# A change to a kernel

A Trainium2 kernel in Tile for eight cores. Each change is traced through the code before it is run; then its result is given, and at the end why.

## The inputs

From the reference program:

~~~python
kernel_name = 'mk_adj_seq_d1_adj_r2_a7f8b7'
~~~

The reference program's inputs, by name, type and shape, before any split over the cores:

~~~text
x: bfloat16 [8, 1024, 256]
adj: bfloat16 [8, 1024, 1024]
L0_gnn_Wq: bfloat16 [256, 256]
L0_gnn_bq: bfloat16 [256]
L0_gnn_Wk: bfloat16 [256, 256]
L0_gnn_bk: bfloat16 [256]
L0_gnn_Wv: bfloat16 [256, 256]
L0_gnn_bv: bfloat16 [256]
L0_gnn_Wo: bfloat16 [256, 256]
L0_gnn_bo: bfloat16 [256]
L0_gnn_gamma: bfloat16 [256]
L0_gnn_beta: bfloat16 [256]
~~~

## The kernel

This version passes the check below.

~~~python
import math
import concourse.bass as bass
from concourse import mybir
from concourse.libnrt import ArmIdentity, PhysicalAddress, get_dma_mask_from_physical
from concourse.masks import make_identity
BF = mybir.dt.bfloat16
F32 = mybir.dt.float32
AF = mybir.ActivationFunctionType
OP = mybir.AluOpType
N, D, H, DK = 1024, 256, 8, 32
NT = N // 128
CH = [(0, 2), (2, 2), (4, 2), (6, 1), (7, 1)]
SCALE = 1.0 / math.sqrt(DK)
LOGICAL = [ArmIdentity(k, n=128).logical for k in range(128)]
def input_shard_spec():
    b = ("core_a", "core_b", "hbm")
    return {"x": (b, None, None), "adj": (b, None, None)}
def kernel(tc, ins, outs):
    nc = tc.nc
    x, adj, out = ins["x"][:, :, :], ins["adj"][:, :, :], outs[0][:, :, :]
    W = {k: ins["L0_gnn_W" + k][:, :] for k in "qkvo"}
    B = {k: ins["L0_gnn_b" + k][:] for k in "qkvo"}
    with (
        tc.tile_pool(name="const", bufs=1) as cp,
        tc.tile_pool(name="work", bufs=4) as wp,
        tc.tile_pool(name="small", bufs=3) as sp,
        tc.tile_pool(name="ps_s", bufs=3, space=bass.MemoryType.PSUM) as ps_s,
        tc.tile_pool(name="ps_o", bufs=1, space=bass.MemoryType.PSUM) as ps_o,
        tc.tile_pool(name="ps_m", bufs=1, space=bass.MemoryType.PSUM) as ps_m,
    ):
        ident = cp.tile([128, 128], BF, name="ident")
        make_identity(nc, ident[:])
        xr = x[0].rearrange("(p t) d -> p t d", t=NT)
        ar = adj[0].rearrange("(p t) k -> p t k", t=NT)
        xs = [cp.tile([128, 2, D], BF, name=f"xs{i}") for i in range(4)]
        wn = {k: cp.tile([128, 2, D], BF, name=f"wn_{k}") for k in "qkvo"}
        adjn = [cp.tile([128, nt, N], BF, name=f"adjn{c}") for c, (_, nt) in enumerate(CH)]
        b8 = cp.tile([6, 128], BF, name="b8")
        bo = cp.tile([1, D], BF, name="bo")
        gb = cp.tile([128, 2, D], BF, name="gb")
        def load_x(eng, i):
            eng.dma_start(xs[i][:], xr[:, 2 * i : 2 * i + 2, :])
        def load_w(eng, k):
            eng.dma_start(wn[k][:], W[k].rearrange("(a p) d -> p a d", p=128))
        def load_adj(eng, c):
            t0, nt = CH[c]
            eng.dma_start(adjn[c][:], ar[:, t0 : t0 + nt, :])
        load_x(nc.sync, 0)
        load_w(nc.scalar, "k")
        load_w(nc.sync, "q")
        nc.scalar.dma_start(b8[0:2, :], B["q"].rearrange("(g p) -> g p", p=128))
        nc.scalar.dma_start(b8[2:4, :], B["k"].rearrange("(g p) -> g p", p=128))
        load_x(nc.sync, 1)
        load_adj(nc.sync, 0)
        load_w(nc.scalar, "v")
        load_x(nc.sync, 2)
        load_x(nc.sync, 3)
        load_adj(nc.sync, 1)
        nc.gpsimd.dma_start(b8[4:6, :], B["v"].rearrange("(g p) -> g p", p=128))
        load_w(nc.sync, "o")
        nc.gpsimd.dma_start(bo[:], B["o"].unsqueeze(0))
        nc.gpsimd.dma_start(gb[:, 0, :], ins["L0_gnn_gamma"][:].unsqueeze(0).to_broadcast([128, D]))
        nc.gpsimd.dma_start(gb[:, 1, :], ins["L0_gnn_beta"][:].unsqueeze(0).to_broadcast([128, D]))
        for c in range(2, len(CH)):
            load_adj(nc.sync, c)
        one = cp.tile([128, 128], BF, name="one")
        nc.vector.memset(one[:], 1.0)
        mhalf = cp.tile([128, 2], F32, name="mhalf")
        nc.vector.memset(mhalf[:], -0.5)
        warm = sp.tile([128, 1], F32, name="warm")
        nc.scalar.activation(warm[:], mhalf[:, 0:1], AF.Exp)
        wT = {k: cp.tile([128, 2, D], BF, name=f"wT_{k}") for k in "qkvo"}
        xT = [cp.tile([128, 2, 256], BF, name=f"xT{i}") for i in range(4)]
        qT = [cp.tile([128, 2, nt * 128], BF, name=f"qT{c}") for c, (_, nt) in enumerate(CH)]
        kT = [cp.tile([128, 2, 256], BF, name=f"kT{i}") for i in range(4)]
        v_sb = [cp.tile([128, 2, H, DK + 1], BF, name=f"v{i}") for i in range(4)]
        for i in range(4):
            nc.vector.memset(v_sb[i][:, :, :, DK : DK + 1], 1.0)
        adjT = [cp.tile([128, NT, nt, 128], BF, name=f"adjT{c}") for c, (_, nt) in enumerate(CH)]
        bT = cp.tile([128, 6], F32, name="bT")
        bvT = cp.tile([128, 2], BF, name="bvT")
        brow = cp.tile([1, D], BF, name="brow")
        def ps(pool, shape, dt):
            return (
                ps_s.tile(shape, dt, name="s_ps", tag="s") if pool == "s" else ps_m.tile(shape, dt, name="m_ps", tag="m")
            )
        def evict(eng, dst, src, bias=None):
            if eng is nc.scalar:
                if bias is None:
                    nc.scalar.copy(dst, src)
                else:
                    nc.scalar.activation(dst, src, AF.Identity, bias=bias)
            elif bias is None:
                nc.vector.tensor_copy(dst, src)
            else:
                nc.vector.tensor_scalar(dst, src, bias, None, op0=OP.add)
        def w_part(k, gs, pool, eng):
            pt = ps(pool, [128, 2, D], BF)
            for a in range(2):
                for g in gs:
                    nc.tensor.transpose(
                        pt[:, a, g * 128 : (g + 1) * 128], wn[k][:, g, a * 128 : (a + 1) * 128], ident[:]
                    )
            sl = slice(gs[0] * 128, (gs[-1] + 1) * 128)
            evict(eng, wT[k][:, :, sl], pt[:, :, sl])
        def x_part(i, pool, eng):
            pt = ps(pool, [128, 2, 256], BF)
            for a in range(2):
                for j in range(2):
                    nc.tensor.transpose(
                        pt[:, a, j * 128 : (j + 1) * 128], xs[i][:, j, a * 128 : (a + 1) * 128], ident[:]
                    )
            evict(eng, xT[i][:], pt[:])
        def bias_part(pool):
            pt = ps(pool, [128, 6], BF)
            nc.tensor.transpose(pt[:, 0:4], b8[0:4, :], ident[0:4, 0:4])
            nc.vector.tensor_copy(bT[:, 0:4], pt[:, 0:4])
        def proj(dst, k, g, i, sl, pool, eng):
            n = sl.stop - sl.start
            pp = ps(pool, [128, n], F32)
            for a in range(2):
                nc.tensor.matmul(
                    pp[:], wT[k][:, a, g * 128 : (g + 1) * 128], xT[i][:, a, sl], start=(a == 0), stop=(a == 1)
                )
            col = (0 if k == "q" else 2) + g
            evict(eng, dst, pp[:], bias=bT[:, col : col + 1])
        def k_part(i, g, pool, eng):
            proj(kT[i][:, g, :], "k", g, i, slice(0, 256), pool, eng)
        def q_part(c, g, pool, eng):
            t0, nt = CH[c]
            o = (t0 % 2) * 128
            proj(qT[c][:, g, :], "q", g, t0 // 2, slice(o, o + nt * 128), pool, eng)
        def v_part(i, pool, eng):
            pv_ = ps(pool, [128, 2, D], F32)
            for j in range(2):
                for a in range(2):
                    nc.tensor.matmul(
                        pv_[:, j, :], xT[i][:, a, j * 128 : (j + 1) * 128], wT["v"][:, a, :],
                        start=(a == 0), stop=(a == 1),
                    )
            evict(eng, v_sb[i][:, :, :, 0:DK], pv_[:].rearrange("p t (h d) -> p t h d", h=H))
        def brow_part(pool):
            pt = ps(pool, [128, 6], BF)
            nc.tensor.transpose(pt[:, 0:6], b8[:], ident[0:6, 0:6])
            nc.vector.tensor_copy(bvT[:], pt[:, 4:6])
            pb = ps(pool, [1, D], F32)
            for a in range(2):
                nc.tensor.matmul(pb[:], bvT[:, a : a + 1], wT["o"][:, a, :], start=(a == 0), stop=False)
            nc.tensor.matmul(pb[:], one[0:1, 0:1], bo[:], start=False, stop=True)
            nc.vector.tensor_copy(brow[:], pb[:])
        def adj_part(c, hf, pool):
            nt = CH[c][1]
            nj = 8 // nt
            pt = ps(pool, [128, nj, nt, 128], BF)
            src = adjn[c][:].rearrange("p t (k j) -> p t j k", j=NT)
            for j in range(nj):
                for t in range(nt):
                    nc.tensor.transpose(pt[:, j, t, :], src[:, t, hf * nj + j, :], ident[:])
            nc.vector.tensor_scalar(adjT[c][:, hf * nj : hf * nj + nj, :, :], pt[:], 1e-8, None, op0=OP.max)
        onat = [cp.tile([128, nt, 2, 128], BF, name=f"onat{c}") for c, (_, nt) in enumerate(CH)]
        oT = [cp.tile([128, 2, nt * 128], BF, name=f"oT{c}") for c, (_, nt) in enumerate(CH)]
        ysb = [cp.tile([128, nt, D], BF, name=f"ysb{c}") for c, (_, nt) in enumerate(CH)]
        recv = [cp.tile([128, 8, nt * D], BF, name=f"recv{c}") for c, (_, nt) in enumerate(CH)]
        outv = out.rearrange("r (p t) d -> p r t d", t=NT)
        def tail(c):
            t0, nt = CH[c]
            last = c == len(CH) - 1
            py = ps("m", [128, nt, D], F32)
            for t in range(nt):
                tt = t0 + t
                nc.tensor.matmul(py[:, t, :], ident[:], xs[tt // 2][:, tt % 2, :], start=True, stop=False)
                nc.tensor.matmul(py[:, t, :], one[0:1, :], brow[:], start=False, stop=False)
                for g in range(2):
                    nc.tensor.matmul(
                        py[:, t, :], oT[c][:, g, t * 128 : (t + 1) * 128], wT["o"][:, g, :],
                        start=False, stop=(g == 1),
                    )
            st = sp.tile([128, nt, 6], F32, name="st")
            mv = sp.tile([128, nt, 2], F32, name="mv")
            rs = sp.tile([128, nt], F32, name="rs")
            for t in range(nt):
                nc.vector.bn_stats(st[:, t, :], py[:, t, :])
                nc.vector.bn_aggr(mv[:, t, :], st[:, t, :])
            nc.vector.tensor_scalar(rs[:], mv[:, :, 1], 1e-5, None, op0=OP.add)
            nc.gpsimd.tensor_tensor(rs[:], rs[:], mhalf[:, 0:nt], op=OP.pow)
            z = sp.tile([128, nt, D], BF, name="z")
            for t in range(nt):
                nc.vector.tensor_scalar(
                    z[:, t, :], py[:, t, :], mv[:, t, 0:1], rs[:, t : t + 1], op0=OP.subtract, op1=OP.mult
                )
            eng = nc.vector if last else nc.gpsimd
            eng.tensor_tensor(z[:], z[:], gb[:, 0:1, :].to_broadcast([128, nt, D]), op=OP.mult)
            eng.tensor_tensor(ysb[c][:], z[:], gb[:, 1:2, :].to_broadcast([128, nt, D]), op=OP.add)
        with tc.collective(
            replica_groups=[list(range(8))], shared_outs=[r[:] for r in recv], sems=len(CH)
        ) as cc:
            def exchange(c):
                t0, nt = CH[c]
                for arm in tc.SwitchCoreId([mybir.EngineType.Pool, mybir.EngineType.SP], n=128):
                    me = arm.logical % 8
                    base = int(arm) // 8 * 8
                    zero = next(PhysicalAddress.from_phys(k) for k in range(base, base + 8) if LOGICAL[k] % 8 == 0)
                    if me:
                        cc.remote_dma(
                            recv[c][:, me, :],
                            ysb[c][:].rearrange("p t d -> p (t d)"),
                            remote_sem=cc.sems[c],
                            pid=zero.pnc,
                            routing_id=zero.rid,
                            dma_engine_mask=get_dma_mask_from_physical(arm.pa.phys, zero.phys),
                        )
                    else:
                        total = sum(
                            bin(get_dma_mask_from_physical(k, zero.phys)).count("1")
                            for k in range(base, base + 8)
                            if k != zero.phys
                        )
                        if c == 0:
                            cc.wait_entry_barrier(synchronizes=[recv[0][:]])
                        cc.wait_inc(cc.sems[c], total, acquire=[recv[c][:]])
                        nc.sync.dma_start(outv[:, 0, t0 : t0 + nt, :], ysb[c][:])
                        nc.sync.dma_start(
                            outv[:, 1:8, t0 : t0 + nt, :],
                            recv[c][:, 1:8, :].rearrange("p r (t d) -> p r t d", t=nt),
                        )
            bats = []
            for c, (t0, nt) in enumerate(CH):
                for g in range(2):
                    nb = 2 * nt
                    bats += [(c, g, i, nb) for i in range(nb)]
            sps, pms, ops = {}, {}, {}
            def score(b):
                c, g, i, nb = bats[b]
                nt = CH[c][1]
                nk = NT // nb
                s = [ps_s.tile([128, 2, nk, nt * 128], F32, name="s_ps", tag="s") for _ in range(2)]
                for k2 in range(nk):
                    kt = i * nk + k2
                    for h in range(4):
                        r = h * DK
                        nc.tensor.matmul(
                            s[h // 2][:, h % 2, k2, :],
                            kT[kt // 2][r : r + DK, g, (kt % 2) * 128 : (kt % 2) * 128 + 128],
                            qT[c][r : r + DK, g, :],
                            start=True,
                            stop=True,
                        )
                sps[b] = s
            def soft(b):
                c, g, i, nb = bats[b]
                nt = CH[c][1]
                nk = NT // nb
                pe = wp.tile([128, 4, 512], BF, name="pe")
                s = sps.pop(b)
                for pr in range(2):
                    nc.scalar.activation(
                        pe[:, 2 * pr : 2 * pr + 2, :], s[pr][:].rearrange("p h k q -> p h (k q)"), AF.Exp, scale=SCALE
                    )
                pm = wp.tile([128, 4, nk, nt * 128], BF, name="pm")
                hs = [slice(0, 4)] if 0 < b < len(bats) - 1 else [slice(0, 2), slice(2, 4)]
                for sl in hs:
                    nc.vector.tensor_tensor(
                        pm[:, sl].rearrange("p h k q -> p h (k q)"),
                        pe[:, sl, :],
                        adjT[c][:, i * nk : (i + 1) * nk, :, :]
                        .rearrange("p k t q -> p (k t q)")
                        .unsqueeze(1)
                        .to_broadcast([128, sl.stop - sl.start, 512]),
                        op=OP.mult,
                    )
                pms[b] = pm
            def pv(b):
                c, g, i, nb = bats[b]
                nt = CH[c][1]
                nk = NT // nb
                if i == 0:
                    ops[c, g] = ps_o.tile([128, nt, 4, DK + 1], F32, name="o_ps", tag="o")
                o, pm = ops[c, g], pms.pop(b)
                for k2 in range(nk):
                    kt = i * nk + k2
                    for h in range(4):
                        for t in range(nt):
                            nc.tensor.matmul(
                                o[:, t, h, :],
                                pm[:, h, k2, t * 128 : (t + 1) * 128],
                                v_sb[kt // 2][:, kt % 2, g * 4 + h, :],
                                start=(i == 0 and k2 == 0 and h == 0 and t == 0),
                                stop=(i == nb - 1 and k2 == nk - 1 and h == 3 and t == nt - 1),
                                skip_group_check=True,
                            )
                if i == nb - 1:
                    rc = sp.tile([128, nt, 4, 1], F32, name="rc")
                    nc.vector.reciprocal(rc[:], o[:, :, :, DK : DK + 1])
                    nc.vector.tensor_tensor(
                        onat[c][:, :, g, :].rearrange("p t (h d) -> p t h d", h=4),
                        o[:, :, :, 0:DK],
                        rc[:].to_broadcast([128, nt, 4, DK]),
                        op=OP.mult,
                    )
            def o_part(c, g):
                nt = CH[c][1]
                pt = ps("m", [128, nt, 128], BF)
                for t in range(nt):
                    nc.tensor.transpose(pt[:, t, :], onat[c][:, t, g, :], ident[:])
                nc.vector.tensor_copy(oT[c][:, g, :], pt[:].rearrange("p t q -> p (t q)"))
            S_, V_ = nc.scalar, nc.vector
            bias_part("m")
            w_part("k", [0], "s", V_)
            x_part(0, "s", S_)
            w_part("q", [0], "s", V_)
            k_part(0, 0, "s", V_)
            q_part(0, 0, "s", S_)
            score(0)
            x_part(1, "m", S_)
            k_part(1, 0, "m", V_)
            score(1)
            adj_part(0, 0, "m")
            w_part("v", [0, 1], "m", V_)
            v_part(0, "m", V_)
            soft(0)
            todo = {
                0: [lambda: x_part(2, "m", V_), lambda: k_part(2, 0, "m", V_), lambda: v_part(1, "m", V_)],
                1: [lambda: x_part(3, "m", V_), lambda: k_part(3, 0, "m", V_), lambda: adj_part(0, 1, "m")],
                2: [lambda: v_part(2, "m", V_), lambda: w_part("k", [1], "m", V_), lambda: w_part("q", [1], "m", V_),
                    lambda: k_part(0, 1, "m", V_), lambda: q_part(0, 1, "m", V_)],
                3: [lambda: v_part(3, "m", V_), lambda: k_part(1, 1, "m", V_)],
                4: [lambda: k_part(2, 1, "m", V_), lambda: k_part(3, 1, "m", V_), lambda: q_part(1, 0, "m", V_)],
                5: [lambda: adj_part(1, 0, "m"), lambda: w_part("o", [0, 1], "m", V_)],
                6: [lambda: adj_part(1, 1, "m"), lambda: q_part(1, 1, "m", V_)],
                7: [lambda: brow_part("m")],
            }
            def add(b, *fs):
                todo.setdefault(b, []).extend(fs)
            first = {c: min(b for b in range(len(bats)) if bats[b][0] == c) for c in range(len(CH))}
            for c in range(2, len(CH)):
                nb = bats[first[c]][3]
                f = first[c]
                add(f - 4, lambda c=c: q_part(c, 0, "m", V_))
                add(f - 3, lambda c=c: adj_part(c, 0, "m"))
                if CH[c][1] == 2:
                    add(f - 2, lambda c=c: adj_part(c, 1, "m"))
                add(f - 2, lambda c=c: q_part(c, 1, "m", V_))
            for c in range(len(CH)):
                f, nb = first[c], bats[first[c]][3]
                add(f + nb + 1, lambda c=c: o_part(c, 0))
                if c + 1 < len(CH):
                    add(f + 2 * nb + 1, lambda c=c: o_part(c, 1), lambda c=c: tail(c))
                    add(f + 2 * nb + 2, lambda c=c: exchange(c))
            n = len(bats)
            for b in range(n):
                if b:
                    soft(b)
                if b == 0:
                    pass
                elif b + 1 < n:
                    score(b + 1)
                if b:
                    pv(b - 1)
                for f in todo.get(b, []):
                    f()
            pv(n - 1)
            o_part(len(CH) - 1, 1)
            tail(len(CH) - 1)
            exchange(len(CH) - 1)
~~~

## The check

Each version is built for the chip and then run in the instruction-level simulator with its race detector on. The run must end, and the outputs must be finite and agree with the reference within bounds. A version can fail by a data race, a semaphore race, a deadlock, NaN or inf, wrong values, a read of memory that it has not written, or a refusal by the build. The simulator fills memory that was never written with NaN and refuses most reads of bytes that still belong to an earlier tile. Tile gives a tile its slot at its first write; tiles of one tag take their slots in the order in which the code first writes them, while other ready work may be reordered; a deadlock over slots is found when the kernel is built.

## Change 1, to the kernel above

~~~diff
--- before.py
+++ after.py
@@ -23,7 +23,7 @@
     with (
         tc.tile_pool(name="const", bufs=1) as cp,
         tc.tile_pool(name="work", bufs=4) as wp,
-        tc.tile_pool(name="small", bufs=3) as sp,
+        tc.tile_pool(name="small", bufs=4) as sp,
         tc.tile_pool(name="ps_s", bufs=3, space=bass.MemoryType.PSUM) as ps_s,
         tc.tile_pool(name="ps_o", bufs=1, space=bass.MemoryType.PSUM) as ps_o,
         tc.tile_pool(name="ps_m", bufs=1, space=bass.MemoryType.PSUM) as ps_m,
@@ -47,23 +47,22 @@
             eng.dma_start(adjn[c][:], ar[:, t0 : t0 + nt, :])
         load_x(nc.sync, 0)
         load_w(nc.scalar, "k")
-        load_w(nc.sync, "q")
-        nc.scalar.dma_start(b8[0:2, :], B["q"].rearrange("(g p) -> g p", p=128))
-        nc.scalar.dma_start(b8[2:4, :], B["k"].rearrange("(g p) -> g p", p=128))
         load_x(nc.sync, 1)
-        load_adj(nc.sync, 0)
-        load_w(nc.scalar, "v")
+        load_w(nc.scalar, "q")
+        for i, k in enumerate("qkv"):
+            nc.gpsimd.dma_start(b8[2 * i : 2 * i + 2, :], B[k].rearrange("(g p) -> g p", p=128))
         load_x(nc.sync, 2)
         load_x(nc.sync, 3)
+        load_w(nc.sync, "v")
+        load_adj(nc.sync, 0)
         load_adj(nc.sync, 1)
-        nc.gpsimd.dma_start(b8[4:6, :], B["v"].rearrange("(g p) -> g p", p=128))
         load_w(nc.sync, "o")
-        nc.gpsimd.dma_start(bo[:], B["o"].unsqueeze(0))
-        nc.gpsimd.dma_start(gb[:, 0, :], ins["L0_gnn_gamma"][:].unsqueeze(0).to_broadcast([128, D]))
-        nc.gpsimd.dma_start(gb[:, 1, :], ins["L0_gnn_beta"][:].unsqueeze(0).to_broadcast([128, D]))
+        nc.sync.dma_start(bo[:], B["o"].unsqueeze(0))
+        nc.sync.dma_start(gb[:, 0, :], ins["L0_gnn_gamma"][:].unsqueeze(0).to_broadcast([128, D]))
+        nc.sync.dma_start(gb[:, 1, :], ins["L0_gnn_beta"][:].unsqueeze(0).to_broadcast([128, D]))
         for c in range(2, len(CH)):
             load_adj(nc.sync, c)
-        one = cp.tile([128, 128], BF, name="one")
+        one = cp.tile([128, 512], BF, name="one")
         nc.vector.memset(one[:], 1.0)
         mhalf = cp.tile([128, 2], F32, name="mhalf")
         nc.vector.memset(mhalf[:], -0.5)
@@ -71,19 +70,27 @@
         nc.scalar.activation(warm[:], mhalf[:, 0:1], AF.Exp)
         wT = {k: cp.tile([128, 2, D], BF, name=f"wT_{k}") for k in "qkvo"}
         xT = [cp.tile([128, 2, 256], BF, name=f"xT{i}") for i in range(4)]
-        qT = [cp.tile([128, 2, nt * 128], BF, name=f"qT{c}") for c, (_, nt) in enumerate(CH)]
-        kT = [cp.tile([128, 2, 256], BF, name=f"kT{i}") for i in range(4)]
-        v_sb = [cp.tile([128, 2, H, DK + 1], BF, name=f"v{i}") for i in range(4)]
-        for i in range(4):
-            nc.vector.memset(v_sb[i][:, :, :, DK : DK + 1], 1.0)
+        qT = cp.tile([128, 2, N], BF, name="qT")
+        kT = cp.tile([128, 2, N], BF, name="kT")
+        v_sb = cp.tile([128, NT, H, DK + 1], BF, name="v_sb")
+        nc.vector.memset(v_sb[:, :, :, DK : DK + 1], 1.0)
         adjT = [cp.tile([128, NT, nt, 128], BF, name=f"adjT{c}") for c, (_, nt) in enumerate(CH)]
         bT = cp.tile([128, 6], F32, name="bT")
         bvT = cp.tile([128, 2], BF, name="bvT")
         brow = cp.tile([1, D], BF, name="brow")
+        onat = [cp.tile([128, nt, 2, 128], BF, name=f"onat{c}") for c, (_, nt) in enumerate(CH)]
+        oT = [cp.tile([128, 2, nt * 128], BF, name=f"oT{c}") for c, (_, nt) in enumerate(CH)]
+        ysb = [cp.tile([128, nt, D], BF, name=f"ysb{c}") for c, (_, nt) in enumerate(CH)]
+        recv = [cp.tile([128, 8, nt * D], BF, name=f"recv{c}") for c, (_, nt) in enumerate(CH)]
+        outv = out.rearrange("r (p t) d -> p r t d", t=NT)
+        S_, V_ = nc.scalar, nc.vector
+        LAST = len(CH) - 1
         def ps(pool, shape, dt):
-            return (
-                ps_s.tile(shape, dt, name="s_ps", tag="s") if pool == "s" else ps_m.tile(shape, dt, name="m_ps", tag="m")
-            )
+            if pool == "s":
+                return ps_s.tile(shape, dt, name="s_ps", tag="s")
+            if pool == "o":
+                return ps_o.tile(shape, dt, name="o_ps", tag="o")
+            return ps_m.tile(shape, dt, name="m_ps", tag="m")
         def evict(eng, dst, src, bias=None):
             if eng is nc.scalar:
                 if bias is None:
@@ -94,103 +101,122 @@
                 nc.vector.tensor_copy(dst, src)
             else:
                 nc.vector.tensor_scalar(dst, src, bias, None, op0=OP.add)
-        def w_part(k, gs, pool, eng):
-            pt = ps(pool, [128, 2, D], BF)
+        def w_mm(pt, k, gs):
             for a in range(2):
-                for g in gs:
+                for n, g in enumerate(gs):
                     nc.tensor.transpose(
-                        pt[:, a, g * 128 : (g + 1) * 128], wn[k][:, g, a * 128 : (a + 1) * 128], ident[:]
-                    )
-            sl = slice(gs[0] * 128, (gs[-1] + 1) * 128)
-            evict(eng, wT[k][:, :, sl], pt[:, :, sl])
-        def x_part(i, pool, eng):
-            pt = ps(pool, [128, 2, 256], BF)
+                        pt[:, a, n * 128 : (n + 1) * 128], wn[k][:, g, a * 128 : (a + 1) * 128], ident[:]
+                    )
+        def x_mm(pt, i):
             for a in range(2):
                 for j in range(2):
                     nc.tensor.transpose(
                         pt[:, a, j * 128 : (j + 1) * 128], xs[i][:, j, a * 128 : (a + 1) * 128], ident[:]
                     )
-            evict(eng, xT[i][:], pt[:])
-        def bias_part(pool):
-            pt = ps(pool, [128, 6], BF)
-            nc.tensor.transpose(pt[:, 0:4], b8[0:4, :], ident[0:4, 0:4])
-            nc.vector.tensor_copy(bT[:, 0:4], pt[:, 0:4])
-        def proj(dst, k, g, i, sl, pool, eng):
-            n = sl.stop - sl.start
-            pp = ps(pool, [128, n], F32)
+        def proj_mm(pp, k, g, i):
             for a in range(2):
                 nc.tensor.matmul(
-                    pp[:], wT[k][:, a, g * 128 : (g + 1) * 128], xT[i][:, a, sl], start=(a == 0), stop=(a == 1)
+                    pp, wT[k][:, a, g * 128 : (g + 1) * 128], xT[i][:, a, :], start=(a == 0), stop=(a == 1)
                 )
-            col = (0 if k == "q" else 2) + g
-            evict(eng, dst, pp[:], bias=bT[:, col : col + 1])
-        def k_part(i, g, pool, eng):
-            proj(kT[i][:, g, :], "k", g, i, slice(0, 256), pool, eng)
-        def q_part(c, g, pool, eng):
-            t0, nt = CH[c]
-            o = (t0 % 2) * 128
-            proj(qT[c][:, g, :], "q", g, t0 // 2, slice(o, o + nt * 128), pool, eng)
-        def v_part(i, pool, eng):
-            pv_ = ps(pool, [128, 2, D], F32)
+        def w_step(k, pool="m"):
+            pt = ps(pool, [128, 2, 256], BF)
+            w_mm(pt, k, [0, 1])
+            return lambda: evict(V_, wT[k][:], pt[:])
+        def wkq1_step():
+            pt = ps("m", [128, 2, 2, 128], BF)
+            w_mm(pt[:, 0], "k", [1])
+            w_mm(pt[:, 1], "q", [1])
+            def ev():
+                evict(V_, wT["k"][:, :, 128:256], pt[:, 0])
+                evict(V_, wT["q"][:, :, 128:256], pt[:, 1])
+            return ev
+        def p_step(k, g, pairs, pool="m"):
+            pp = ps(pool, [128, len(pairs) * 256], F32)
+            for n, i in enumerate(pairs):
+                proj_mm(pp[:, n * 256 : (n + 1) * 256], k, g, i)
+            dst = (kT if k == "k" else qT)[:, g, pairs[0] * 256 : (pairs[-1] + 1) * 256]
+            col = (2 if k == "k" else 0) + g
+            return lambda: evict(V_, dst, pp[:], bias=bT[:, col : col + 1])
+        def v_step(i, pool="m"):
+            pp = ps(pool, [128, 2, D], F32)
             for j in range(2):
                 for a in range(2):
                     nc.tensor.matmul(
-                        pv_[:, j, :], xT[i][:, a, j * 128 : (j + 1) * 128], wT["v"][:, a, :],
+                        pp[:, j, :], xT[i][:, a, j * 128 : (j + 1) * 128], wT["v"][:, a, :],
                         start=(a == 0), stop=(a == 1),
                     )
-            evict(eng, v_sb[i][:, :, :, 0:DK], pv_[:].rearrange("p t (h d) -> p t h d", h=H))
-        def brow_part(pool):
-            pt = ps(pool, [128, 6], BF)
-            nc.tensor.transpose(pt[:, 0:6], b8[:], ident[0:6, 0:6])
-            nc.vector.tensor_copy(bvT[:], pt[:, 4:6])
-            pb = ps(pool, [1, D], F32)
+            return lambda: evict(
+                V_, v_sb[:, 2 * i : 2 * i + 2, :, 0:DK], pp[:].rearrange("p t (h d) -> p t h d", h=H)
+            )
+        def brow_step():
+            pb = ps("m", [1, D], F32)
             for a in range(2):
                 nc.tensor.matmul(pb[:], bvT[:, a : a + 1], wT["o"][:, a, :], start=(a == 0), stop=False)
             nc.tensor.matmul(pb[:], one[0:1, 0:1], bo[:], start=False, stop=True)
-            nc.vector.tensor_copy(brow[:], pb[:])
-        def adj_part(c, hf, pool):
+            return lambda: evict(V_, brow[:], pb[:])
+        def adj_step(c, hf):
             nt = CH[c][1]
             nj = 8 // nt
-            pt = ps(pool, [128, nj, nt, 128], BF)
+            pt = ps("m", [128, nj, nt, 128], BF)
             src = adjn[c][:].rearrange("p t (k j) -> p t j k", j=NT)
             for j in range(nj):
                 for t in range(nt):
                     nc.tensor.transpose(pt[:, j, t, :], src[:, t, hf * nj + j, :], ident[:])
-            nc.vector.tensor_scalar(adjT[c][:, hf * nj : hf * nj + nj, :, :], pt[:], 1e-8, None, op0=OP.max)
-        onat = [cp.tile([128, nt, 2, 128], BF, name=f"onat{c}") for c, (_, nt) in enumerate(CH)]
-        oT = [cp.tile([128, 2, nt * 128], BF, name=f"oT{c}") for c, (_, nt) in enumerate(CH)]
-        ysb = [cp.tile([128, nt, D], BF, name=f"ysb{c}") for c, (_, nt) in enumerate(CH)]
-        recv = [cp.tile([128, 8, nt * D], BF, name=f"recv{c}") for c, (_, nt) in enumerate(CH)]
-        outv = out.rearrange("r (p t) d -> p r t d", t=NT)
-        def tail(c):
+            return lambda: nc.vector.tensor_scalar(
+                adjT[c][:, hf * nj : hf * nj + nj, :, :], pt[:], 1e-8, None, op0=OP.max
+            )
+        def o_step(c, gs):
+            nt = CH[c][1]
+            pt = ps("m", [128, len(gs), nt, 128], BF)
+            for n, g in enumerate(gs):
+                for t in range(nt):
+                    nc.tensor.transpose(pt[:, n, t, :], onat[c][:, t, g, :], ident[:])
+            return lambda: evict(
+                V_, oT[c][:, gs[0] : gs[-1] + 1, :], pt[:].rearrange("p g t q -> p g (t q)")
+            )
+        def y_step(c):
             t0, nt = CH[c]
-            last = c == len(CH) - 1
             py = ps("m", [128, nt, D], F32)
             for t in range(nt):
                 tt = t0 + t
                 nc.tensor.matmul(py[:, t, :], ident[:], xs[tt // 2][:, tt % 2, :], start=True, stop=False)
-                nc.tensor.matmul(py[:, t, :], one[0:1, :], brow[:], start=False, stop=False)
+                nc.tensor.matmul(py[:, t, :], one[0:1, 0:128], brow[:], start=False, stop=False)
                 for g in range(2):
                     nc.tensor.matmul(
                         py[:, t, :], oT[c][:, g, t * 128 : (t + 1) * 128], wT["o"][:, g, :],
                         start=False, stop=(g == 1),
                     )
-            st = sp.tile([128, nt, 6], F32, name="st")
-            mv = sp.tile([128, nt, 2], F32, name="mv")
-            rs = sp.tile([128, nt], F32, name="rs")
-            for t in range(nt):
-                nc.vector.bn_stats(st[:, t, :], py[:, t, :])
-                nc.vector.bn_aggr(mv[:, t, :], st[:, t, :])
-            nc.vector.tensor_scalar(rs[:], mv[:, :, 1], 1e-5, None, op0=OP.add)
-            nc.gpsimd.tensor_tensor(rs[:], rs[:], mhalf[:, 0:nt], op=OP.pow)
-            z = sp.tile([128, nt, D], BF, name="z")
-            for t in range(nt):
-                nc.vector.tensor_scalar(
-                    z[:, t, :], py[:, t, :], mv[:, t, 0:1], rs[:, t : t + 1], op0=OP.subtract, op1=OP.mult
-                )
-            eng = nc.vector if last else nc.gpsimd
-            eng.tensor_tensor(z[:], z[:], gb[:, 0:1, :].to_broadcast([128, nt, D]), op=OP.mult)
-            eng.tensor_tensor(ysb[c][:], z[:], gb[:, 1:2, :].to_broadcast([128, nt, D]), op=OP.add)
+            def ev():
+                st = sp.tile([128, nt, 6], F32, name="st")
+                mv = sp.tile([128, nt, 2], F32, name="mv")
+                rs = sp.tile([128, nt], F32, name="rs")
+                z = sp.tile([128, nt, D], F32, name="z")
+                for t in range(nt):
+                    nc.vector.bn_stats(st[:, t, :], py[:, t, :])
+                if c != LAST:
+                    ysrc = sp.tile([128, nt, D], F32, name="ysrc")
+                    nc.vector.tensor_copy(ysrc[:], py[:])
+                for t in range(nt):
+                    nc.vector.bn_aggr(mv[:, t, :], st[:, t, :])
+                nc.vector.tensor_scalar(rs[:], mv[:, :, 1], 1e-5, None, op0=OP.add)
+                nc.gpsimd.tensor_tensor(rs[:], rs[:], mhalf[:, 0:nt], op=OP.pow)
+                if c == LAST:
+                    for t in range(nt):
+                        nc.vector.scalar_tensor_tensor(
+                            z[:, t, :], py[:, t, :], mv[:, t, 0:1], gb[:, 0, :], op0=OP.subtract, op1=OP.mult
+                        )
+                        nc.vector.scalar_tensor_tensor(
+                            ysb[c][:, t, :], z[:, t, :], rs[:, t : t + 1], gb[:, 1, :], op0=OP.mult, op1=OP.add
+                        )
+                else:
+                    for t in range(nt):
+                        nc.gpsimd.tensor_scalar(
+                            z[:, t, :], ysrc[:, t, :], mv[:, t, 0:1], rs[:, t : t + 1],
+                            op0=OP.subtract, op1=OP.mult,
+                        )
+                    nc.gpsimd.tensor_tensor(z[:], z[:], gb[:, 0:1, :].to_broadcast([128, nt, D]), op=OP.mult)
+                    nc.gpsimd.tensor_tensor(ysb[c][:], z[:], gb[:, 1:2, :].to_broadcast([128, nt, D]), op=OP.add)
+            return ev
         with tc.collective(
             replica_groups=[list(range(8))], shared_outs=[r[:] for r in recv], sems=len(CH)
         ) as cc:
@@ -228,67 +254,74 @@
                 for g in range(2):
                     nb = 2 * nt
                     bats += [(c, g, i, nb) for i in range(nb)]
-            sps, pms, ops = {}, {}, {}
+            n = len(bats)
+            sps, pes, pms, ops = {}, {}, {}, {}
             def score(b):
                 c, g, i, nb = bats[b]
-                nt = CH[c][1]
+                t0, nt = CH[c]
                 nk = NT // nb
-                s = [ps_s.tile([128, 2, nk, nt * 128], F32, name="s_ps", tag="s") for _ in range(2)]
+                s = [ps("s", [128, 2, nk, nt * 128], F32) for _ in range(2)]
                 for k2 in range(nk):
                     kt = i * nk + k2
                     for h in range(4):
                         r = h * DK
                         nc.tensor.matmul(
                             s[h // 2][:, h % 2, k2, :],
-                            kT[kt // 2][r : r + DK, g, (kt % 2) * 128 : (kt % 2) * 128 + 128],
-                            qT[c][r : r + DK, g, :],
+                            kT[r : r + DK, g, kt * 128 : (kt + 1) * 128],
+                            qT[r : r + DK, g, t0 * 128 : (t0 + nt) * 128],
                             start=True,
                             stop=True,
                         )
                 sps[b] = s
             def soft(b):
+                pes[b] = wp.tile([128, 4, 512], BF, name="pe")
+                s = sps.pop(b)
+                for pr in range(2):
+                    nc.scalar.activation(
+                        pes[b][:, 2 * pr : 2 * pr + 2, :],
+                        s[pr][:].rearrange("p h k q -> p h (k q)"),
+                        AF.Exp,
+                        scale=SCALE,
+                    )
+            def mask(b, eng, lo, hi):
                 c, g, i, nb = bats[b]
                 nt = CH[c][1]
                 nk = NT // nb
-                pe = wp.tile([128, 4, 512], BF, name="pe")
-                s = sps.pop(b)
-                for pr in range(2):
-                    nc.scalar.activation(
-                        pe[:, 2 * pr : 2 * pr + 2, :], s[pr][:].rearrange("p h k q -> p h (k q)"), AF.Exp, scale=SCALE
-                    )
-                pm = wp.tile([128, 4, nk, nt * 128], BF, name="pm")
-                hs = [slice(0, 4)] if 0 < b < len(bats) - 1 else [slice(0, 2), slice(2, 4)]
-                for sl in hs:
-                    nc.vector.tensor_tensor(
-                        pm[:, sl].rearrange("p h k q -> p h (k q)"),
-                        pe[:, sl, :],
-                        adjT[c][:, i * nk : (i + 1) * nk, :, :]
-                        .rearrange("p k t q -> p (k t q)")
-                        .unsqueeze(1)
-                        .to_broadcast([128, sl.stop - sl.start, 512]),
-                        op=OP.mult,
-                    )
-                pms[b] = pm
+                if b not in pms:
+                    pms[b] = wp.tile([128, 4, nk, nt * 128], BF, name="pm")
+                eng.tensor_tensor(
+                    pms[b][:, lo:hi].rearrange("p h k q -> p h (k q)"),
+                    pes[b][:, lo:hi, :],
+                    adjT[c][:, i * nk : (i + 1) * nk, :, :]
+                    .rearrange("p k t q -> p (k t q)")
+                    .unsqueeze(1)
+                    .to_broadcast([128, hi - lo, 512]),
+                    op=OP.mult,
+                )
             def pv(b):
                 c, g, i, nb = bats[b]
                 nt = CH[c][1]
                 nk = NT // nb
                 if i == 0:
-                    ops[c, g] = ps_o.tile([128, nt, 4, DK + 1], F32, name="o_ps", tag="o")
-                o, pm = ops[c, g], pms.pop(b)
-                for k2 in range(nk):
-                    kt = i * nk + k2
-                    for h in range(4):
+                    ops[c, g] = ps("o", [128, nt, 4, DK + 1], F32)
+                o, pm = ops[c, g], pms[b]
+                for h in range(4):
+                    for k2 in range(nk):
+                        kt = i * nk + k2
                         for t in range(nt):
                             nc.tensor.matmul(
                                 o[:, t, h, :],
                                 pm[:, h, k2, t * 128 : (t + 1) * 128],
-                                v_sb[kt // 2][:, kt % 2, g * 4 + h, :],
+                                v_sb[:, kt, g * 4 + h, :],
                                 start=(i == 0 and k2 == 0 and h == 0 and t == 0),
                                 stop=(i == nb - 1 and k2 == nk - 1 and h == 3 and t == nt - 1),
                                 skip_group_check=True,
                             )
+            def norm(b):
+                c, g, i, nb = bats[b]
+                nt = CH[c][1]
                 if i == nb - 1:
+                    o = ops[c, g]
                     rc = sp.tile([128, nt, 4, 1], F32, name="rc")
                     nc.vector.reciprocal(rc[:], o[:, :, :, DK : DK + 1])
                     nc.vector.tensor_tensor(
@@ -297,68 +330,109 @@
                         rc[:].to_broadcast([128, nt, 4, DK]),
                         op=OP.mult,
                     )
-            def o_part(c, g):
-                nt = CH[c][1]
-                pt = ps("m", [128, nt, 128], BF)
-                for t in range(nt):
-                    nc.tensor.transpose(pt[:, t, :], onat[c][:, t, g, :], ident[:])
-                nc.vector.tensor_copy(oT[c][:, g, :], pt[:].rearrange("p t q -> p (t q)"))
-            S_, V_ = nc.scalar, nc.vector
-            bias_part("m")
-            w_part("k", [0], "s", V_)
-            x_part(0, "s", S_)
-            w_part("q", [0], "s", V_)
-            k_part(0, 0, "s", V_)
-            q_part(0, 0, "s", S_)
-            score(0)
-            x_part(1, "m", S_)
-            k_part(1, 0, "m", V_)
-            score(1)
-            adj_part(0, 0, "m")
-            w_part("v", [0, 1], "m", V_)
-            v_part(0, "m", V_)
-            soft(0)
-            todo = {
-                0: [lambda: x_part(2, "m", V_), lambda: k_part(2, 0, "m", V_), lambda: v_part(1, "m", V_)],
-                1: [lambda: x_part(3, "m", V_), lambda: k_part(3, 0, "m", V_), lambda: adj_part(0, 1, "m")],
-                2: [lambda: v_part(2, "m", V_), lambda: w_part("k", [1], "m", V_), lambda: w_part("q", [1], "m", V_),
-                    lambda: k_part(0, 1, "m", V_), lambda: q_part(0, 1, "m", V_)],
-                3: [lambda: v_part(3, "m", V_), lambda: k_part(1, 1, "m", V_)],
-                4: [lambda: k_part(2, 1, "m", V_), lambda: k_part(3, 1, "m", V_), lambda: q_part(1, 0, "m", V_)],
-                5: [lambda: adj_part(1, 0, "m"), lambda: w_part("o", [0, 1], "m", V_)],
-                6: [lambda: adj_part(1, 1, "m"), lambda: q_part(1, 1, "m", V_)],
-                7: [lambda: brow_part("m")],
-            }
-            def add(b, *fs):
-                todo.setdefault(b, []).extend(fs)
-            first = {c: min(b for b in range(len(bats)) if bats[b][0] == c) for c in range(len(CH))}
-            for c in range(2, len(CH)):
-                nb = bats[first[c]][3]
-                f = first[c]
-                add(f - 4, lambda c=c: q_part(c, 0, "m", V_))
-                add(f - 3, lambda c=c: adj_part(c, 0, "m"))
-                if CH[c][1] == 2:
-                    add(f - 2, lambda c=c: adj_part(c, 1, "m"))
-                add(f - 2, lambda c=c: q_part(c, 1, "m", V_))
-            for c in range(len(CH)):
-                f, nb = first[c], bats[first[c]][3]
-                add(f + nb + 1, lambda c=c: o_part(c, 0))
-                if c + 1 < len(CH):
-                    add(f + 2 * nb + 1, lambda c=c: o_part(c, 1), lambda c=c: tail(c))
-                    add(f + 2 * nb + 2, lambda c=c: exchange(c))
-            n = len(bats)
-            for b in range(n):
-                if b:
-                    soft(b)
-                if b == 0:
-                    pass
-                elif b + 1 < n:
-                    score(b + 1)
-                if b:
-                    pv(b - 1)
-                for f in todo.get(b, []):
-                    f()
-            pv(n - 1)
-            o_part(len(CH) - 1, 1)
-            tail(len(CH) - 1)
-            exchange(len(CH) - 1)
+            ET = mybir.EngineType
+            with tc.manual_schedule(engines={ET.PE, ET.DVE, ET.Activation, ET.Pool}):
+                wu = ps("m", [128, 512], F32)
+                for _ in range(5):
+                    nc.tensor.matmul(wu[:], one[:, 0:128], one[:], start=True, stop=True)
+                wx = ps("s", [128, 2, 2, 512], BF)
+                w_mm(wx[:, 0, :, 0:128], "k", [0])
+                x_mm(wx[:, 1, :, 0:256], 0)
+                w_mm(wx[:, 0, :, 128:256], "q", [0])
+                evict(V_, wT["k"][:, :, 0:128], wx[:, 0, :, 0:128])
+                evict(S_, xT[0][:], wx[:, 1, :, 0:256])
+                evict(V_, wT["q"][:, :, 0:128], wx[:, 0, :, 128:256])
+                x1 = ps("o", [128, 2, 256], BF)
+                x_mm(x1, 1)
+                bp = ps("m", [128, 6], BF)
+                nc.tensor.transpose(bp[:], b8[:], ident[0:6, 0:6])
+                nc.vector.tensor_copy(bT[:], bp[:])
+                kq = ps("s", [128, 2, 512], F32)
+                proj_mm(kq[:, 0, 0:256], "k", 0, 0)
+                proj_mm(kq[:, 1, 0:256], "q", 0, 0)
+                evict(V_, kT[:, 0, 0:256], kq[:, 0, 0:256], bias=bT[:, 2:3])
+                evict(S_, qT[:, 0, 0:256], kq[:, 1, 0:256], bias=bT[:, 0:1])
+                evict(V_, xT[1][:], x1[:])
+                x2 = ps("s", [128, 2, 2, 512], BF)
+                x_mm(x2[:, 0, :, 0:256], 2)
+                x_mm(x2[:, 0, :, 256:512], 3)
+                w_mm(x2[:, 1, :, 0:256], "v", [0, 1])
+                score(0)
+                ev = p_step("k", 0, [1])
+                nc.vector.tensor_copy(bvT[:], bT[:, 4:6])
+                ev()
+                evict(V_, xT[2][:], x2[:, 0, :, 0:256])
+                evict(V_, xT[3][:], x2[:, 0, :, 256:512])
+                evict(V_, wT["v"][:], x2[:, 1, :, 0:256])
+                A, C = {}, {}
+                A[0] = [lambda: p_step("k", 0, [2, 3], "o")]
+                C[0] = [lambda: adj_step(0, 0)]
+                A[1] = [lambda: v_step(0)]
+                C[1] = [lambda: v_step(1, "o"), wkq1_step]
+                A[2] = [lambda: adj_step(0, 1)]
+                C[2] = [lambda: p_step("k", 1, [0, 1])]
+                A[3] = [lambda: p_step("q", 1, [0, 1])]
+                C[3] = [lambda: v_step(2)]
+                A[4] = [lambda: p_step("k", 1, [2, 3])]
+                C[4] = [lambda: v_step(3)]
+                A[5] = [lambda: p_step("q", 0, [1])]
+                C[5] = [lambda: adj_step(1, 0)]
+                A[6] = [lambda: w_step("o")]
+                C[6] = [lambda: adj_step(1, 1)]
+                A[7] = [brow_step]
+                C[7] = [lambda: p_step("q", 0, [2, 3])]
+                C[8] = [lambda: p_step("q", 1, [2, 3])]
+                def put(d, w, f):
+                    d.setdefault(w, []).append(f)
+                post = {}
+                f = 0
+                for c, (t0, nt) in enumerate(CH):
+                    nb = 2 * nt
+                    if c > 1:
+                        put(A, f - 3, lambda c=c: adj_step(c, 0))
+                        if nt == 2:
+                            put(A, f - 1, lambda c=c: adj_step(c, 1))
+                    if c < LAST:
+                        put(A, f + 2 * nb + 2, lambda c=c: o_step(c, [0, 1]))
+                        put(C, f + 2 * nb + 2, lambda c=c: y_step(c))
+                        post[f + 2 * nb + 4] = lambda c=c: exchange(c)
+                    else:
+                        put(A, f + nb + 2, lambda c=c: o_step(c, [0]))
+                    f += 2 * nb
+                hold = []
+                for w in range(n + 2):
+                    if w < n:
+                        soft(w)
+                    for fn in A.get(w, []):
+                        hold.append(fn())
+                        if fn is not A[w][-1]:
+                            hold.pop(0)()
+                    ev_a = hold
+                    hold = []
+                    if w < 2:
+                        for e in ev_a:
+                            e()
+                        ev_a = []
+                    if 1 <= w <= n:
+                        if w - 1 < n - 1:
+                            mask(w - 1, nc.vector, 1, 4)
+                        else:
+                            mask(w - 1, nc.vector, 2, 4)
+                    for e in ev_a:
+                        e()
+                    if w >= 2:
+                        pv(w - 2)
+                        norm(w - 2)
+                    if w + 1 < n:
+                        score(w + 1)
+                    for fn in C.get(w, []):
+                        fn()()
+                    if w < n - 1:
+                        mask(w, nc.gpsimd, 0, 1)
+                    elif w == n - 1:
+                        mask(w, nc.vector, 0, 2)
+                    if w in post:
+                        post[w]()
+                o_step(LAST, [1])()
+                y_step(LAST)()
+                exchange(LAST)
~~~

### Trace

1. Diff, in order.
 - `small` goes from 3 to 4 slots per tag.
 - Load queues are reshuffled: `b8` all on gpsimd, `bo` and `gb` on sync.
 - `one` widens to [128,512].
 - `qT`, `kT` and `v_sb` become single tiles.
 - `ps` gains pool "o".
 - Most parts become steps that issue PE work and return their evacuation.
 - The LayerNorm adds `ysrc` and an fp32 `z`, and uses `scalar_tensor_tensor` for the last chunk.
 - `soft` splits into `soft` and `mask` (Pool head 0, DVE heads 1 to 3); `pv` loops h outside k2; `norm` is separate.
 - A `manual_schedule` on PE, DVE, Activation and Pool replaces the old driver, with tables A, C and post.

2. PSUM size. A score tile with nt=2 has nk=2: 2·2·256·4 = 4096 bytes, two banks. With nt=1, nk=4, the size is the same. `wx`, `x2` and `kq` are also 4096. Three slots give six banks. The largest "o" and "m" tiles are 2048, one bank each. The total is eight, exactly what exists.

3. Can fixed order deadlock over slots? It could if a tile's first write preceded, in program order, the last access of the slot's holder.
 - Tag s: `wx`, `kq`, `x2` take slots 0, 1, 2; all `wx` and `kq` evictions precede `score(0)` (0, 1). `score(1)` (2, 0) follows the `x2` evictions and `soft(0)`. Later, `score(w+1)` always follows `soft(w)`.
 - Tag m: `wu`, `bp`, then `p_step("k",0,[1])`, whose `ev()` comes before the loop. In the loop an A step is held across `mask` only, which allocates no m tile, and is evicted before any C step. C steps run `fn()()`. No A entry has two functions: the added keys are 10, 13, 15, 18, 21, 25, 26, 30, 32.
 - Tag o: `x1` is evicted before A[0], A[0] in trip 0, `v_step(1,"o")` in trip 1, and `pv(0)` starts in trip 2. `norm` of a group's last batch runs in the trip before the next group's `pv`.
 Every wait points backward in program order, so no slot cycle forms.

4. Who writes `kT` and `qT` before `score`? `score(0)` reads columns 0:256 of both, from `kq`. `score(1)` in trip 0 reads kT 256:512, from `p_step("k",0,[1])`. `score(2)` in trip 1 reads 512:768, evicted by A[0]. `score(4)` in trip 3 needs kT g=1 (C[2]) and qT g=1 (A[3], evicted before `score`). `score(6)` in trip 5 needs A[4]. `score(8)` in trip 7 needs A[5]. `score(16)` in trip 15 needs C[7]; g=1 comes from C[8]. `wkq1_step` in trip 1 precedes the g=1 projections. All bytes have a writer.

5. Values and adjacency. `pv(0)` in trip 2 uses `v_step(0)`, `pv(1)` uses C[1], `pv(2)` in trip 4 uses C[3], and `pv(3)` in trip 5 uses C[4]. The ones column is set by one memset over all eight kt. `mask(0)` on Pool comes after C[0] has written adjT[0] j 0..3; `mask(2)` needs j 4,5, evicted by A[2] in the same trip. Chunk 1 comes from C[5] and C[6] before 8; chunk 2 from trips 13 and 15 before 16; chunk 3 from 21 before 24; chunk 4 from 25 before 28.

6. Are all heads of `pm` filled? For b=0..30, Pool writes 0:1 in trip b and DVE 1:4 in trip b+1. For b=31, DVE writes 0:2 in trip 31 and 2:4 in trip 32. `pv(b)` runs in trip b+2. With four slots, `pm(b+4)` first appears in trip b+4, after `pv(b)`. Complete.

7. Does the new `pv` order break accumulation? The first matmul is still h=0, k2=0, t=0 of i=0 and carries `start`. The Trainium skill's PSUM page says such a matmul clears the bits of the whole bank over the written quadrants, and later ones overwrite where the bit is clear. All outputs cover 128 partitions with disjoint columns per (t,h), so each column overwrites first and adds after. `stop` still falls on the last matmul. Sequential groups in `p_step` and `y_step` finish before the next start, and cleared bits leave data intact.

8. Bank sharing in `wx`: q transposes enter bank 0 beside the k columns. They precede the k eviction in program order, and that eviction is DVE work in the same bank, so the tracked dependency makes it wait. Activation reads bank 1. In `kq`, k and q occupy separate 2 KiB halves, so DVE and Activation read different banks.

9. Biases. `b8` rows are q, k, v, so `bT` columns 0..1 are q and 2..3 are k; `col` agrees. `bvT` takes columns 4:6, and A[7] reads it after A[6] makes `wT["o"]`. `bo`, gamma and beta leave gpsimd for sync, and the DMA page allows casts only on gpsimd. Is a cast needed? `x`, the weights and two biases already reach BF tiles through sync or scalar. A small doubt stays.

10. LayerNorm. Pool would be barred from PSUM, but it reads `ysrc`, an SBUF copy made by DVE; `py` is touched only by PE and DVE. The last chunk computes (py−mean)·gamma, then ·rs+beta, algebraically the same; each instruction has at most one PSUM tensor. `rs` is produced by Pool before DVE reads it, and Tile orders that. The fp32 `z` raises precision.

11. Output timing. `norm(7)` is in trip 9, `o_step` and `y_step` for chunk 0 in trip 10, `exchange(0)` in 12; then 20, 28 and 32. Chunk 4 takes g=0 in trip 32 after `norm(29)` in trip 31, and g=1 after `norm(31)` in trip 33. Core 0's `wait_inc` may hold its Pool; the senders need nothing later from core 0, so no cycle is visible. How `SwitchCoreId` behaves inside `manual_schedule` is not printed.

12. SBUF growth is a few KiB in `small` and `one`, against large slack.

13. Forecast: no certain fault emerges. The riskiest access is an A step's m tile held across `mask` with one slot; `for e in ev_a:` before `pv` and the C steps closes it. A pass is expected, with remaining doubt over the vectors on sync and the exchange under fixed order.

Verdict before the run: it passes the check (chance of passing: 77 in 100).

### Result

The version passed the check.

## Why change 1 passed

A near version read memory that it had not written, or went out of bounds:

~~~text
concourse.bass_interp.WorkerFailure: Worker process crashed during simulation: 1 (exit code 1), 2 (exit code 1), 3 (exit code 1), 4 (exit code 1), 5 (exit code 1), 6 (exit code 1), 7 (exit code 1), 8 (exit code 1)
Worker 1 raised RuntimeError: Attempt to read data for sbuf tensor adjT0_170 (id: 37) accessed memory that's uninitialized
(The other workers' errors are in this exception's `raised`, and on stderr.)
~~~

From that version to this one:

~~~diff
--- before.py
+++ after.py
@@ -404,8 +404,4 @@
                     if w < n:
                         soft(w)
-                        if w < n - 1:
-                            mask(w, nc.gpsimd, 0, 1)
-                        else:
-                            mask(w, nc.vector, 0, 2)
                     for fn in A.get(w, []):
                         hold.append(fn())
@@ -432,4 +428,8 @@
                     for fn in C.get(w, []):
                         fn()()
+                    if w < n - 1:
+                        mask(w, nc.gpsimd, 0, 1)
+                    elif w == n - 1:
+                        mask(w, nc.vector, 0, 2)
                     if w in post:
                         post[w]()
~~~

The weakest place is the Pool mask of head 0 in the first trips of the loop. `mask(0, nc.gpsimd, 0, 1)` reads `adjT[0]` blocks 0 and 1, and their only writer is the evacuation returned by `adj_step(0, 0)`, which is `C[0]`. In this version `fn()()` for `C[0]` stands before `mask(w, nc.gpsimd, 0, 1)` in trip 0, so the write precedes the read in the code, which also gives the tracked dependency a writer to wait for. Trip 2 is the same: `mask(2)` reads blocks 4 and 5, which `A[2]` evacuates through `ev_a` earlier in that trip.

The near version had the same mask directly after `soft(w)`, ahead of both tables. Its message says a read of `adjT0` met uninitialized memory; the reader is not named, but every read of that tile is a `mask`, and only `mask(0)` in trip 0 and `mask(2)` in trip 2 stood ahead of the writer of their blocks; before `mask(0)` nothing had written the tile at all. The moved block of `mask` calls is the only difference.

The rule comes from the code order and the message: a read placed before its only writer has nothing to wait for. Later chunks have margin: their adjacency steps finish before trips 8, 16, 24 and 28. The pass is a simulator result; a chip run is not run.

The trace in hindsight. Step 5 decided it: it places `mask(0)` after `C[0]` and `mask(2)` after `A[2]`, the order the near version lacked. Step 13 named the held m tile as riskiest; the near run points to the mask instead.

Step 11, "Core 0's `wait_inc` may hold its Pool", is false: without block_collective it executes nothing and holds no engine; later uses of `recv[c]` wait.

Step 12, "a few KiB", is false: `z` grows from 3072 to 8192 bytes, `ysrc` adds 8192 and `one` adds 768, so at least 14080 bytes per partition.

Step 11 left open how the switch behaves inside `manual_schedule`; the pass settles that for this check, and the input list already gives step 9's vectors as bfloat16.

To carry over. When a consumer is split off and placed by hand in a fixed-order loop, check for the first trips that the step writing its operand, here `adj_step`, is evacuated earlier in the code, in the same trip or in one before it.
